# A change to a kernel

A Trainium2 kernel in Tile for eight cores. Each change is traced through the code before it is run; then its result is given, and at the end why.

## The inputs

From the reference program:

~~~python
kernel_name = 'mk_flamingo_gated_d1_seqx_r4_bbd7c3'
~~~

The reference program's inputs, by name, type and shape, before any split over the cores:

~~~text
x: bfloat16 [8, 256, 256]
ctx_1024: bfloat16 [8, 120, 256]
g_xattn: bfloat16 [1]
g_ffn: bfloat16 [1]
L0_xattn_Wq: bfloat16 [256, 256]
L0_xattn_bq: bfloat16 [256]
L0_xattn_Wk: bfloat16 [256, 256]
L0_xattn_bk: bfloat16 [256]
L0_xattn_Wv: bfloat16 [256, 256]
L0_xattn_bv: bfloat16 [256]
L0_ffn_router_w: bfloat16 [8, 256]
L0_ffn_gate_w: bfloat16 [8, 704, 256]
L0_ffn_up_w: bfloat16 [8, 704, 256]
L0_ffn_down_w: bfloat16 [8, 256, 704]
~~~

## The kernel

This version passes the check below.

~~~python
import concourse.bass as bass
import concourse.tile as tile
from concourse import mybir
from concourse.libnrt import PhysicalAddress, get_dma_mask_from_physical, logical_to_physical_core_id
BF = mybir.dt.bfloat16
F16 = mybir.dt.float16
F32 = mybir.dt.float32
ALU = mybir.AluOpType
ACT = mybir.ActivationFunctionType
AX = mybir.AxisListType
G = [list(range(8))]
CORES = ("core_a", "core_b", "hbm")
H, KV, I, E = 256, 120, 704, 8
A = 16
CAP = 2 * A
NS = E * CAP
SPINS1, SPINS2, SPINS3, SPINS4 = 1, 1, 4, 0
BIG = 4096.0
def input_shard_spec():
    return {
        "x": (CORES, None, None),
        "ctx_1024": (CORES, None, None),
        "L0_ffn_gate_w": (CORES, None, None),
        "L0_ffn_up_w": (CORES, None, None),
        "L0_ffn_down_w": (CORES, None, None),
    }
def kernel(tc: tile.TileContext, ins: dict, outs: list) -> None:
    nc = tc.nc
    pe, act, dve, pool, sp = nc.tensor, nc.scalar, nc.vector, nc.gpsimd, nc.sync
    out = outs[0]
    ET = mybir.EngineType
    order = {ET.PE, ET.Activation, ET.DVE, ET.Pool, ET.SP}
    with (
        tc.sbuf_pool(name="sb", bufs=1) as sb,
        tc.psum_pool(name="ps", bufs=1) as ps,
        tc.manual_schedule(engines=order),
    ):
        def st(shape, dt, name):
            return sb.tile(shape, dt, name=name)
        def pf(name):
            return ps.tile([128, 512], F32, name=name, tag="mm", bufs=6)
        def pb(name):
            return ps.tile([128, 1024], BF, name=name, tag="mm", bufs=6)
        disp = [st([128, E, 2 * CAP], BF, "disp%d" % t) for t in range(2)]
        yret = st([128, 2, 2, H], BF, "yret")
        gath = st([128, 2, 8, H], BF, "gath")
        idb = st([128, 128], BF, "idb")
        idf = st([128, 128], F32, "idf")
        oneb = st([128, 128], BF, "oneb")
        warm = st([128, 512], BF, "warm")
        epsb = st([128, 1], F32, "epsb")
        pool.memset(idb[:], 0.0)
        pool.affine_select(out=idb[:], in_=idb[:], pattern=[[1, 128]], compare_op=ALU.not_equal, fill=1.0, base=0, channel_multiplier=-1)
        with (
            tc.collective(replica_groups=G, shared_outs=[disp[0][:], disp[1][:], yret[:], gath[:]], sems=9) as cc,
        ):
            xs = st([128, 2, H], BF, "xs")
            cx = st([KV, H], BF, "cx")
            wq = st([128, 2, H], BF, "wq")
            wk = st([128, 2, H], BF, "wk")
            wv = st([128, 2, H], BF, "wv")
            wg = st([128, 5, H], BF, "wg")
            wu = st([128, 5, H], BF, "wu")
            wt = st([128, H], BF, "wt")
            wd = st([128, 2, I], BF, "wd")
            cb = st([128, 2, 2], BF, "cb")
            bk = st([128, 2], BF, "bk")
            bv = st([1, H], BF, "bv")
            wr = st([E, H], BF, "wr")
            gg = st([128, 2], BF, "gg")
            two = lambda t: t.rearrange("(t p) f -> p t f", p=128)
            col = lambda t: t.rearrange("(t p) -> p t", p=128)
            sp.dma_start(out=xs[:], in_=two(ins["x"][0]))
            act.dma_start(out=cx[:], in_=ins["ctx_1024"][0])
            sp.dma_start(out=wk[:], in_=two(ins["L0_xattn_Wk"][:]))
            act.dma_start(out=wq[:], in_=two(ins["L0_xattn_Wq"][:]))
            act.preload_act_table_set("natural_log_exp_and_others")
            sp.dma_start(out=bk[:], in_=col(ins["L0_xattn_bk"][:]))
            sp.dma_start(out=bv[:], in_=ins["L0_xattn_bv"][:].unsqueeze(0))
            sp.dma_start(out=wr[:], in_=ins["L0_ffn_router_w"][:])
            sp.dma_start(out=wv[:], in_=two(ins["L0_xattn_Wv"][:]))
            sp.dma_start(out=gg[:, 0:1], in_=ins["g_xattn"][:].unsqueeze(0).to_broadcast([128, 1]))
            sp.dma_start(out=gg[:, 1:2], in_=ins["g_ffn"][:].unsqueeze(0).to_broadcast([128, 1]))
            sp.dma_start(out=wg[:], in_=ins["L0_ffn_gate_w"][0, 0:640, :].rearrange("(t p) f -> p t f", p=128))
            sp.dma_start(out=wu[:], in_=ins["L0_ffn_up_w"][0, 0:640, :].rearrange("(t p) f -> p t f", p=128))
            sp.dma_start(out=wt[0:64, :], in_=ins["L0_ffn_up_w"][0, 640:704, :])
            sp.dma_start(out=wt[64:128, :], in_=ins["L0_ffn_gate_w"][0, 640:704, :])
            sp.dma_start(out=wd[:], in_=two(ins["L0_ffn_down_w"][0]))
            dve.memset(warm[:], 0.0)
            dve.memset(oneb[:], 1.0)
            dve.memset(idf[:], 0.0)
            dve.memset(epsb[:], 1e-5)
            a = st([128, 2, 6, NS], BF, "a")
            dT = st([128, 6, H], BF, "dT")
            dve.memset(a[64:128, :, 5, :], 0.0)
            dve.memset(dT[64:128, 5, :], 0.0)
            wrT = st([128, 2, E + 1], BF, "wrT")
            dve.memset(wrT[:, :, E], 1.0)
            tri = st([128, 128], BF, "tri")
            base_row = st([1, E], BF, "base_row")
            ttab = st([128, NS], F16, "ttab")
            tg = st([128, 2], F32, "tg")
            pool.affine_select(out=idf[:], in_=idf[:], pattern=[[1, 128]], compare_op=ALU.not_equal, fill=1.0, base=0, channel_multiplier=-1)
            pool.dma_start(out=cb[:, :, 1], in_=col(ins["L0_xattn_bq"][:]))
            pool.affine_select(out=tri[:], in_=oneb[:], pattern=[[1, 128]], compare_op=ALU.is_ge, fill=0.0, base=0, channel_multiplier=-1)
            pool.affine_select(out=tri[:], in_=tri[:], pattern=[[1, 128]], compare_op=ALU.not_equal, fill=-BIG, base=0, channel_multiplier=-1)
            pool.tensor_scalar(tg[:], gg[:], 20.0, -20.0, ALU.min, ALU.max)
            pool.iota(base_row[:], pattern=[[256, E]], base=int(BIG), channel_multiplier=0, allow_small_or_imprecise_dtypes=True)
            pool.iota(ttab[:].rearrange("p (j e a) -> p j e a", j=2, e=E), pattern=[[A, 2], [256, E], [1, A]], base=0, channel_multiplier=0, allow_small_or_imprecise_dtypes=True)
            x1_p = [ps.tile([128, 512], F32, name="x1_p%d" % t, tag="x1", bufs=2) for t in range(2)]
            spin_p = pf("spin_p")
            def spin(n):
                pe.matmul(spin_p[:, 0:n], lhsT=warm[:, 0:128], rhs=warm[:, 0:n], start=True, stop=True, skip_group_check=True)
            for i in range(4):
                spin(512)
            s6 = st([128, 2, 6], F32, "s6")
            mv1 = st([128, 2, 2], F32, "mv1")
            msd = st([128, 2, 2], F32, "msd")
            lnv = st([128, 2], F32, "lnv")
            rr = st([128, 2], F32, "rr")
            cT = st([128, 2, 128], BF, "cT")
            xT = st([128, 2, 256], BF, "xT")
            for ht in range(2):
                xT_p = pb("xT_p")
                for t in range(2):
                    pe.transpose(xT_p[:, t * 128:(t + 1) * 128], xs[:, t, ht * 128:(ht + 1) * 128], idb[:])
                act.copy(xT[:, ht, :], xT_p[:, 0:256])
            for t in range(2):
                dve.bn_stats(out=s6[:, t, :], in_=xs[:, t, :])
            cT_p = pb("cT_p")
            for ht in range(2):
                pe.transpose(cT_p[:, ht * 128: ht * 128 + KV], cx[:, ht * 128:(ht + 1) * 128], idb[0:KV, 0:KV])
            dve.tensor_copy(cT[:, :, 0:KV], cT_p[:, 0:256].rearrange("p (a b) -> p a b", a=2)[:, :, 0:KV])
            for t in range(2):
                dve.bn_aggr(out=mv1[:, t, :], in_=s6[:, t, :])
            act.activation(lnv[:], mv1[:, :, 1], ACT.Ln, bias=epsb[:], scale=1.0)
            act.activation(msd[:, :, 1], lnv[:], ACT.Exp, scale=0.5)
            act.activation(rr[:], lnv[:], ACT.Exp, scale=-0.5)
            dve.tensor_scalar(msd[:, :, 0], mv1[:, :, 0], -1.0, None, ALU.mult)
            spin(256)
            KT_p = pf("KT_p")
            for dt in range(2):
                for ht in range(2):
                    pe.matmul(KT_p[:, dt * 128: dt * 128 + KV], lhsT=wk[:, ht, dt * 128:(dt + 1) * 128], rhs=cT[:, ht, 0:KV], start=(ht == 0), stop=(ht == 1))
            KT = st([128, 2, 128], BF, "KT")
            dve.tensor_tensor(out=KT[:, :, 0:KV], in0=KT_p[:, 0:256].rearrange("p (a b) -> p a b", a=2)[:, :, 0:KV],
                              in1=bk[:].unsqueeze(2).to_broadcast([128, 2, KV]), op=ALU.add)
            cs_p = pf("cs_p")
            for dt in range(2):
                for ht in range(2):
                    pe.matmul(cs_p[:, dt:dt + 1], lhsT=wq[:, ht, dt * 128:(dt + 1) * 128], rhs=oneb[:, 0:1], start=(ht == 0), stop=(ht == 1))
            dve.tensor_copy(cb[:, :, 0], cs_p[:, 0:2])
            QT = st([128, 2, 256], BF, "QT")
            for dt in range(2):
                QT_p = pf("QT_p")
                for ht in range(2):
                    pe.matmul(QT_p[:, 0:256], lhsT=wq[:, ht, dt * 128:(dt + 1) * 128], rhs=xT[:, ht, :], start=(ht == 0), stop=(ht == 1))
                (dve.tensor_copy if dt else act.copy)(QT[:, dt, :], QT_p[:, 0:256])
            ms_p = pf("ms_p")
            for t in range(2):
                pe.transpose(ms_p[0:2, t * 128:(t + 1) * 128], msd[:, t, :], idf[:])
            msr = st([2, 256], F32, "msr")
            act.copy(msr[:], ms_p[0:2, 0:256])
            tgb = st([128, 2], F32, "tgb")
            act.activation(tg[:], tg[:], ACT.Exp, scale=2.0)
            pool.tensor_scalar(tg[:], tg[:], 1.0, None, ALU.add)
            sc_p = pf("sc_p")
            for dt in range(2):
                pe.matmul(sc_p[0:2, 0:KV], lhsT=cb[:, dt, :], rhs=KT[:, dt, 0:KV], start=(dt == 0), stop=(dt == 1))
            scr = st([2, 128], F32, "scr")
            dve.tensor_copy(scr[:, 0:KV], sc_p[0:2, 0:KV])
            wr_p = pb("wr_p")
            for ht in range(2):
                pe.transpose(wr_p[:, ht * E:(ht + 1) * E], wr[:, ht * 128:(ht + 1) * 128], idb[0:E, 0:E])
            wrR = st([128, 2, E], BF, "wrR")
            dve.tensor_copy(wrR[:].rearrange("p a b -> p (a b)"), wr_p[:, 0:2 * E])
            S_p = [pf("S_p%d" % t) for t in range(2)]
            for t in range(2):
                for dt in range(2):
                    pe.matmul(S_p[t][:, 0:KV], lhsT=QT[:, dt, t * 128:(t + 1) * 128], rhs=KT[:, dt, 0:KV], start=(dt == 0), stop=False)
            VT_p = pf("VT_p")
            VT = st([128, 2, 128], BF, "VT")
            vto = [VT_p[:, dt * 128: dt * 128 + KV] for dt in range(2)]
            for dt in range(2):
                for ht in range(2):
                    pe.matmul(vto[dt], lhsT=wv[:, ht, dt * 128:(dt + 1) * 128], rhs=cT[:, ht, 0:KV], start=(dt == 0 and ht == 0), stop=False, skip_group_check=True)
            for dt in range(2):
                pe.matmul(vto[dt], lhsT=bv[0:1, dt * 128:(dt + 1) * 128], rhs=oneb[0:1, 0:KV], start=False, stop=True, skip_group_check=True)
            dve.tensor_copy(VT[:, :, 0:KV], VT_p[:, 0:256].rearrange("p (a b) -> p a b", a=2)[:, :, 0:KV])
            dve.reciprocal(tg[:], tg[:])
            pool.tensor_scalar(tgb[:], tg[:], -2.0, 1.0, ALU.mult, ALU.add)
            pool.tensor_scalar(tgb[:, 0:1], tgb[:, 0:1], 1.0 / 16.0, None, ALU.mult)
            for t in range(2):
                pe.matmul(S_p[t][:, 0:KV], lhsT=msr[:, t * 128:(t + 1) * 128], rhs=scr[:, 0:KV], start=False, stop=True)
            ws_p = pf("ws_p")
            for ht in range(2):
                pe.matmul(ws_p[:, 0:E], lhsT=oneb[:], rhs=wrR[:, ht, :], start=(ht == 0), stop=(ht == 1))
            V_p = pf("V_p")
            V = st([KV, H], BF, "V")
            for ht in range(2):
                pe.matmul(V_p[0:KV, 0:H], lhsT=cT[:, ht, 0:KV], rhs=wv[:, ht, :], start=(ht == 0), stop=False)
            pe.matmul(V_p[0:KV, 0:H], lhsT=oneb[0:1, 0:KV], rhs=bv[:], start=False, stop=True)
            for t in range(2):
                pe.matmul(x1_p[t][:, 0:H], lhsT=idb[:], rhs=xs[:, t, :], start=True, stop=False, skip_group_check=True)
            for i in range(SPINS1):
                spin(512)
            def w_transposes(w, kt):
                w_p = pb("w_p")
                for it in range(5):
                    pe.transpose(w_p[:, it * 128:(it + 1) * 128], w[:, it, kt * 128:(kt + 1) * 128], idb[:])
                return w_p
            mx = st([128, 2], F32, "mx")
            nm = st([128, 2], F32, "nm")
            Pu = st([128, 2, 128], BF, "Pu")
            sm = st([128, 2], F32, "sm")
            rs = st([128, 2], F32, "rs")
            Pn = st([128, 2, 128], BF, "Pn")
            for t in range(2):
                dve.tensor_reduce(out=mx[:, t:t + 1], in_=S_p[t][:, 0:KV], axis=AX.X, op=ALU.max, negate=True)
                dve.tensor_mul(nm[:, t:t + 1], mx[:, t:t + 1], rr[:, t:t + 1])
                act.activation(Pu[:, t, 0:KV], S_p[t][:, 0:KV], ACT.Exp, bias=nm[:, t:t + 1], scale=rr[:, t:t + 1], accum_out=sm[:, t:t + 1])
            dve.scalar_tensor_tensor(out=wrT[:, :, 0:E], in0=ws_p[:, 0:E].unsqueeze(1).to_broadcast([128, 2, E]), scalar=-1.0 / H,
                                     in1=wrR[:], op0=ALU.mult, op1=ALU.add)
            for t in range(2):
                dve.reciprocal(rs[:, t:t + 1], sm[:, t:t + 1])
                dve.tensor_scalar(Pn[:, t, 0:KV], Pu[:, t, 0:KV], rs[:, t:t + 1], tgb[:, 0:1], ALU.mult, ALU.mult)
            act.copy(V[:], V_p[0:KV, 0:H])
            VW_p = pf("VW_p")
            for dt in range(2):
                pe.matmul(VW_p[0:KV, 0:E + 1], lhsT=VT[:, dt, 0:KV], rhs=wrT[:, dt, :], start=(dt == 0), stop=(dt == 1))
            VW = st([KV, E + 1], BF, "VW")
            act.copy(VW[:], VW_p[0:KV, 0:E + 1])
            lc_p = pf("lc_p")
            lg3 = lc_p[:, 0:2 * E + 2].rearrange("p (t e) -> p t e", t=2)
            cd3 = lc_p[:, 2 * E + 2:4 * E + 2].rearrange("p (t e) -> p t e", t=2)
            first = True
            for t in range(2):
                for ht in range(2):
                    pe.matmul(lg3[:, t, :], lhsT=xT[:, ht, t * 128:(t + 1) * 128], rhs=wrT[:, ht, :], start=first, stop=False, skip_group_check=True)
                    first = False
                pe.matmul(cd3[:, t, :], lhsT=oneb[0:1, :], rhs=base_row[:], start=False, stop=False, skip_group_check=True)
            gT = st([128, 2, 640], BF, "gT")
            uT = st([128, 2, 640], BF, "uT")
            tT = st([128, 2, 128], BF, "tT")
            PT = st([KV, 2, 128], BF, "PT")
            for t in range(2):
                PT_p = pb("PT_p")
                pe.transpose(PT_p[0:KV, 0:128], Pn[:, t, 0:KV], idb[:])
                dve.tensor_copy(PT[:, t, :], PT_p[0:KV, 0:128])
            gp0 = w_transposes(wg, 0)
            act.copy(gT[:, 0, :], gp0[:, 0:640])
            for i in range(SPINS4):
                spin(512)
            for t in range(2):
                pe.matmul(lg3[:, t, :], lhsT=PT[:, t, :], rhs=VW[:], start=False, stop=True, skip_group_check=True)
            for t in range(2):
                pe.matmul(x1_p[t][:, 0:H], lhsT=PT[:, t, :], rhs=V[:], start=False, stop=False, skip_group_check=True)
            gp1 = w_transposes(wg, 1)
            for i in range(SPINS2):
                spin(512)
            nm2 = st([128, 3], F32, "nm2")
            sq = st([128, H], F32, "sq")
            s62 = st([128, 6], F32, "s62")
            mv2 = st([128, 2, 2], F32, "mv2")
            lnv2 = st([128, 2], F32, "lnv2")
            r2 = st([128, 2], F32, "r2")
            lmax = st([128, 2], F32, "lmax")
            oh = st([128, 2, E], BF, "oh")
            slot = st([128, 2], F32, "slot")
            x1c = st([128, 2, H], BF, "x1c")
            P = st([128, 2, NS], BF, "P")
            P01 = st([128, 2, NS], BF, "P01")
            dve.tensor_scalar(nm2[:, 0:2], lg3[:, :, E], -1.0 / H, None, ALU.mult)
            dve.tensor_scalar(nm2[:, 2:3], lg3[:, 1, E:E + 1], -1.0 / (16 * H), None, ALU.mult)
            dve.tensor_reduce(out=lmax[:], in_=lg3[:, :, 0:E], axis=AX.X, op=ALU.max)
            dve.bn_stats(out=s62[:], in_=x1_p[0][:, 0:H])
            dve.tensor_tensor(out=oh[:], in0=lg3[:, :, 0:E], in1=lmax[:].unsqueeze(2).to_broadcast([128, 2, E]), op=ALU.is_equal)
            dve.bn_aggr(out=mv2[:, 0, :], in_=s62[:])
            act.activation(sq[:], x1_p[1][:, 0:H], ACT.Square, scale=1.0 / 16, bias=nm2[:, 2:3], accum_out=mv2[:, 1, 1:2])
            act.activation(x1c[:, 0, :], x1_p[0][:, 0:H], ACT.Identity, bias=nm2[:, 0:1])
            act.activation(lnv2[:], mv2[:, :, 1], ACT.Ln, bias=epsb[:], scale=1.0)
            act.activation(r2[:], lnv2[:], ACT.Exp, scale=-0.5)
            for t in range(2):
                pe.matmul(cd3[:, t, :], lhsT=tri[:], rhs=oh[:, t, :], start=False, stop=True, skip_group_check=True)
            dve.tensor_reduce(out=slot[:], in_=cd3, axis=AX.X, op=ALU.min)
            dve.tensor_scalar(x1c[:, 1, :], x1_p[1][:, 0:H], nm2[:, 1:2], None, ALU.add)
            for t in range(2):
                dve.tensor_scalar(P[:, t, :], ttab[:], slot[:, t:t + 1], r2[:, t:t + 1], ALU.is_equal, ALU.mult)
            for i in range(SPINS3):
                spin(512)
            xsend = [st([128, E, 2, CAP], BF, "xsend%d" % t) for t in range(2)]
            inc = []
            for t in range(2):
                for ht in range(2):
                    xe_p = pf("xe_p")
                    pe.matmul(xe_p[:, 0:NS], lhsT=x1c[:, t, ht * 128:(ht + 1) * 128], rhs=P[:, t, :], start=True, stop=True)
                    src = xe_p[:, 0:NS].rearrange("p (j e a) -> p j e a", j=2, e=E)
                    dst = xsend[t][:, :, ht, :].rearrange("p e (j a) -> p j e a", j=2)
                    (dve.tensor_copy if ht else act.copy)(dst, src)
                inc.append(cc.remote_dma_broadcast_einops(
                    disp[t][:], xsend[t][:].rearrange("p e a c -> p e (a c)"), remote_sem=cc.sems[t], rearrange="R p S f -> S p R f"))
            for t in range(2):
                pool.tensor_scalar(P01[:, t, :], ttab[:], slot[:, t:t + 1], None, ALU.is_equal)
            act.preload_act_table_set("silu_and_others")
            dve.tensor_copy(gT[:, 1, :], gp1[:, 0:640])
            tp = pb("tp")
            for kt in range(2):
                pe.transpose(tp[:, kt * 128:(kt + 1) * 128], wt[:, kt * 128:(kt + 1) * 128], idb[:])
            dve.tensor_copy(tT[:].rearrange("p a b -> p (a b)"), tp[:, 0:256])
            for kt in range(2):
                up = w_transposes(wu, kt)
                dve.tensor_copy(uT[:, kt, :], up[:, 0:640])
            dp = []
            for half in range(2):
                w_p = pb("w_p")
                dp.append(w_p)
                for q in range(3):
                    it = half * 3 + q
                    n = 128 if it < 5 else 64
                    for ht in range(2):
                        pe.transpose(w_p[0:n, (q * 2 + ht) * 128:(q * 2 + ht + 1) * 128], wd[:, ht, it * 128: it * 128 + n], idb[:])
            ysend = st([128, 2, 2, H], BF, "ysend")
            PTr = st([128, 2, 2, 128], BF, "PTr")
            y_p = {}
            def up_stage(t, its):
                rhs = [disp[t][:].rearrange("p s (k j a) -> p k j s a", k=2, j=2)[:, kt] for kt in range(2)]
                for it in its:
                    g_p = pf("g_p")
                    sg = sb.tile([128, NS], F32, name="sg", tag="sg", bufs=3)
                    if it == 5:
                        for kt in range(2):
                            pe.matmul(g_p[:, 0:NS], lhsT=tT[:, kt, :], rhs=rhs[kt], start=(kt == 0), stop=(kt == 1))
                        act.activation(sg[0:64, :], g_p[64:128, 0:NS], ACT.Silu)
                        dve.tensor_mul(a[0:64, t, 5, :], sg[0:64, :], g_p[0:64, 0:NS])
                    else:
                        u_p = pf("u_p")
                        for (o, wT) in ((g_p, gT), (u_p, uT)):
                            for kt in range(2):
                                pe.matmul(o[:, 0:NS], lhsT=wT[:, kt, it * 128:(it + 1) * 128], rhs=rhs[kt], start=(kt == 0), stop=(kt == 1))
                        act.activation(sg[:], g_p[:, 0:NS], ACT.Silu)
                        dve.tensor_mul(a[:, t, it, :], sg[:], u_p[:, 0:NS])
            def down_stage(t, j, its):
                if its[0] == 5:
                    y_p[t, j] = pf("y_p")
                for it in its:
                    pe.matmul(y_p[t, j][:, 0:H], lhsT=a[:, t, it, j * 128:(j + 1) * 128], rhs=dT[:, it, :], start=(it == 5), stop=(it == 4))
                if its[-1] == 4:
                    if j:
                        act.activation(ysend[:, t, j, :], y_p[t, j][:, 0:H], ACT.Copy, scale=tgb[:, 1:2])
                    else:
                        dve.tensor_scalar(ysend[:, t, j, :], y_p[t, j][:, 0:H], tgb[:, 1:2], None, ALU.mult)
            def send_y(t, j0, j1, sem):
                return cc.remote_dma_broadcast_einops(
                    yret[:, t, j0:j1, :], ysend[:, t, j0:j1, :], remote_sem=cc.sems[sem], rearrange="R (S a) j f -> S (R a) j f")
            fin = [st([128, H], BF, "fin%d" % t) for t in range(2)]
            def combine(t, js):
                for j in js:
                    pe.matmul(x1_p[t][:, 0:H], lhsT=PTr[:, t, j, :], rhs=yret[:, t, j, :], start=False, stop=(j == 1), skip_group_check=True)
                if js[-1] == 1:
                    act.copy(fin[t][:], x1_p[t][:, 0:H])
            def gather(t):
                for arm in tc.SwitchCoreId([ET.Pool, ET.SP], n=128):
                    r = arm.logical % 8
                    root = logical_to_physical_core_id(arm.logical - r)
                    me = arm.pa.phys
                    pa = PhysicalAddress.from_phys(root)
                    mask = get_dma_mask_from_physical(me, root) if me != root else 0xFFFF
                    cc.remote_dma(gath[:, t, r, :], fin[t][:],
                                  remote_sem=cc.sems[5 + t], local_sem=cc.sems[7 + t], pid=pa.pnc, routing_id=pa.rid, dma_engine_mask=mask)
                    if t == 1:
                        for u in range(2):
                            cc.wait_inc(cc.sems[7 + u], bin(mask).count("1"), acquire_for_writing=[fin[u][:]], block_collective=True)
                    if r == 0:
                        tot = 16 + sum(
                            bin(get_dma_mask_from_physical(logical_to_physical_core_id(arm.logical + q), me)).count("1") for q in range(1, 8))
                        cc.wait_inc(cc.sems[5 + t], tot, acquire=[gath[:, t]])
                        sp.dma_start(out=out.rearrange("r (t p) f -> p t r f", p=128)[:, t], in_=gath[:, t])
            def pt_stage(t):
                pt_p = pb("pt_p")
                for j in range(2):
                    pe.transpose(pt_p[:, j * 128:(j + 1) * 128], P01[:, t, j * 128:(j + 1) * 128], idb[:])
                act.copy(PTr[:, t].rearrange("p a b -> p (a b)"), pt_p[:, 0:256])
            cc.wait_inc(cc.sems[0], inc[0], acquire=[disp[0][:]])
            dve.tensor_copy(dT[:, 3:5, :].rearrange("p a b -> p (a b)"), dp[1][:, 0:512])
            dve.tensor_copy(dT[0:64, 5, :], dp[1][0:64, 512:768])
            up_stage(0, (5, 0, 1))
            act.copy(dT[:, 0:3, :].rearrange("p a b -> p (a b)"), dp[0][:, 0:768])
            up_stage(0, (2, 3))
            up_stage(0, (4,))
            cc.wait_inc(cc.sems[1], inc[1], acquire=[disp[1][:]])
            up_stage(1, (5,))
            down_stage(0, 0, (5, 0, 1, 2, 3))
            down_stage(0, 1, (5, 0, 1, 2, 3))
            down_stage(0, 0, (4,))
            down_stage(0, 1, (4,))
            inc_y0 = send_y(0, 0, 2, 2)
            up_stage(1, (0, 1))
            pt_stage(0)
            up_stage(1, (2, 3, 4))
            cc.wait_inc(cc.sems[2], inc_y0, acquire=[yret[:, 0]])
            combine(0, (0, 1))
            gather(0)
            down_stage(1, 0, (5, 0, 1, 2, 3, 4))
            inc_y1 = [send_y(1, 0, 1, 3)]
            down_stage(1, 1, (5, 0, 1, 2, 3, 4))
            inc_y1.append(send_y(1, 1, 2, 4))
            pt_stage(1)
            for j in range(2):
                cc.wait_inc(cc.sems[3 + j], inc_y1[j], acquire=[yret[:, 1, j, :]])
                combine(1, (j,))
            gather(1)
~~~

## The check

Each version is built for the chip and then run in the instruction-level simulator with its race detector on. The run must end, and the outputs must be finite and agree with the reference within bounds. A version can fail by a data race, a semaphore race, a deadlock, NaN or inf, wrong values, a read of memory that it has not written, or a refusal by the build. The simulator fills memory that was never written with NaN and refuses most reads of bytes that still belong to an earlier tile. Tile gives a tile its slot at its first write; tiles of one tag take their slots in the order in which the code first writes them, while other ready work may be reordered; a deadlock over slots is found when the kernel is built.

## Change 1, to the kernel above

~~~diff
--- before.py
+++ after.py
@@ -20,9 +20,6 @@
     return {
         "x": (CORES, None, None),
         "ctx_1024": (CORES, None, None),
-        "L0_ffn_gate_w": (CORES, None, None),
-        "L0_ffn_up_w": (CORES, None, None),
-        "L0_ffn_down_w": (CORES, None, None),
     }
 def kernel(tc: tile.TileContext, ins: dict, outs: list) -> None:
     nc = tc.nc
@@ -81,11 +78,14 @@
             sp.dma_start(out=wv[:], in_=two(ins["L0_xattn_Wv"][:]))
             sp.dma_start(out=gg[:, 0:1], in_=ins["g_xattn"][:].unsqueeze(0).to_broadcast([128, 1]))
             sp.dma_start(out=gg[:, 1:2], in_=ins["g_ffn"][:].unsqueeze(0).to_broadcast([128, 1]))
-            sp.dma_start(out=wg[:], in_=ins["L0_ffn_gate_w"][0, 0:640, :].rearrange("(t p) f -> p t f", p=128))
-            sp.dma_start(out=wu[:], in_=ins["L0_ffn_up_w"][0, 0:640, :].rearrange("(t p) f -> p t f", p=128))
-            sp.dma_start(out=wt[0:64, :], in_=ins["L0_ffn_up_w"][0, 640:704, :])
-            sp.dma_start(out=wt[64:128, :], in_=ins["L0_ffn_gate_w"][0, 640:704, :])
-            sp.dma_start(out=wd[:], in_=two(ins["L0_ffn_down_w"][0]))
+            def load_expert(e, wg, wu, wt, wd):
+                g, u, d = (ins["L0_ffn_%s_w" % n][bass.ds(e, 1)].rearrange("e a b -> (e a) b") for n in ("gate", "up", "down"))
+                sp.dma_start(out=wg[:], in_=g[0:640, :].rearrange("(t p) f -> p t f", p=128))
+                sp.dma_start(out=wu[:], in_=u[0:640, :].rearrange("(t p) f -> p t f", p=128))
+                sp.dma_start(out=wt[0:64, :], in_=u[640:704, :])
+                sp.dma_start(out=wt[64:128, :], in_=g[640:704, :])
+                sp.dma_start(out=wd[:], in_=two(d))
+            load_expert(sp.partition_id(), wg, wu, wt, wd)
             dve.memset(warm[:], 0.0)
             dve.memset(oneb[:], 1.0)
             dve.memset(idf[:], 0.0)
@@ -204,8 +204,8 @@
                 pe.matmul(x1_p[t][:, 0:H], lhsT=idb[:], rhs=xs[:, t, :], start=True, stop=False, skip_group_check=True)
             for i in range(SPINS1):
                 spin(512)
-            def w_transposes(w, kt):
-                w_p = pb("w_p")
+            def w_transposes(w, kt, w_p=None):
+                w_p = w_p or pb("w_p")
                 for it in range(5):
                     pe.transpose(w_p[:, it * 128:(it + 1) * 128], w[:, it, kt * 128:(kt + 1) * 128], idb[:])
                 return w_p
@@ -282,10 +282,16 @@
             act.activation(r2[:], lnv2[:], ACT.Exp, scale=-0.5)
             for t in range(2):
                 pe.matmul(cd3[:, t, :], lhsT=tri[:], rhs=oh[:, t, :], start=False, stop=True, skip_group_check=True)
+            ct3 = lc_p[:, 4 * E + 2:6 * E + 2]
+            pe.matmul(ct3, lhsT=oneb[:], rhs=oh[:].rearrange("p t e -> p (t e)"), start=False, stop=True, skip_group_check=True)
             dve.tensor_reduce(out=slot[:], in_=cd3, axis=AX.X, op=ALU.min)
+            cmax = st([128, 1], F32, "cmax")
+            full = st([128, 1], mybir.dt.int32, "full")
+            dve.tensor_reduce(out=cmax[:], in_=ct3, axis=AX.X, op=ALU.max)
             dve.tensor_scalar(x1c[:, 1, :], x1_p[1][:, 0:H], nm2[:, 1:2], None, ALU.add)
             for t in range(2):
                 dve.tensor_scalar(P[:, t, :], ttab[:], slot[:, t:t + 1], r2[:, t:t + 1], ALU.is_equal, ALU.mult)
+            dve.tensor_scalar(full[:], cmax[:], float(CAP), None, ALU.is_gt)
             for i in range(SPINS3):
                 spin(512)
             xsend = [st([128, E, 2, CAP], BF, "xsend%d" % t) for t in range(2)]
@@ -319,6 +325,75 @@
                     n = 128 if it < 5 else 64
                     for ht in range(2):
                         pe.transpose(w_p[0:n, (q * 2 + ht) * 128:(q * 2 + ht + 1) * 128], wd[:, ht, it * 128: it * 128 + n], idb[:])
+            fg = st([128, 5, H], BF, "fg")
+            fu = st([128, 5, H], BF, "fu")
+            ft = st([128, H], BF, "ft")
+            fd = st([128, 2, I], BF, "fd")
+            fgT = st([128, 2, 640], BF, "fgT")
+            fuT = st([128, 2, 640], BF, "fuT")
+            ftT = st([128, 2, 128], BF, "ftT")
+            fdT = st([128, 6, H], BF, "fdT")
+            fa = st([128, 6, 256], BF, "fa")
+            fsg = st([128, 256], F32, "fsg")
+            xnT = st([128, 2, 256], BF, "xnT")
+            dg = st([128, 128], BF, "dg")
+            ebase = st([128, E], F32, "ebase")
+            msk = st([128, 2, E], F32, "msk")
+            mlo = st([128, E], F32, "mlo")
+            fy = st([128, H], BF, "fy")
+            over = nc.values_load(full[0:1, 0:1], engines=(ET.PE, ET.Activation, ET.DVE, ET.SP, ET.Pool), min_val=0, max_val=1)
+            with tc.If(over != 0, preferred_fallthrough_block=False):
+                fw = pb("fw")
+                fp = [pf("fp%d" % t) for t in range(2)]
+                pool.iota(ebase[:], pattern=[[256, E]], base=0, channel_multiplier=0, allow_small_or_imprecise_dtypes=True)
+                dve.memset(fa[64:128, 5, :], 0.0)
+                dve.memset(fdT[64:128, 5, :], 0.0)
+                for t in range(2):
+                    dve.tensor_scalar(mlo[:], ebase[:], -1.0, slot[:, t:t + 1], ALU.mult, ALU.add)
+                    dve.tensor_scalar(msk[:, t, :], mlo[:], float(CAP), None, ALU.is_ge)
+                    dve.tensor_scalar(mlo[:], mlo[:], 256.0, tgb[:, 1:2], ALU.is_lt, ALU.mult)
+                    dve.tensor_mul(msk[:, t, :], msk[:, t, :], mlo[:])
+                    dve.tensor_scalar(dg[:], idb[:], r2[:, t:t + 1], None, ALU.mult)
+                    for ht in range(2):
+                        xt_p = fp[ht]
+                        pe.matmul(xt_p[:, 0:128], lhsT=x1c[:, t, ht * 128:(ht + 1) * 128], rhs=dg[:], start=True, stop=True)
+                        dve.tensor_copy(xnT[:, ht, t * 128:(t + 1) * 128], xt_p[:, 0:128])
+                with tc.For_i(0, E, 1) as e:
+                    load_expert(e, fg, fu, ft, fd)
+                    for kt in range(2):
+                        for (w, wT) in ((fg, fgT), (fu, fuT)):
+                            w_p = w_transposes(w, kt, fw)
+                            dve.tensor_copy(wT[:, kt, :], w_p[:, 0:640])
+                    w_p = fw
+                    for kt in range(2):
+                        pe.transpose(w_p[:, kt * 128:(kt + 1) * 128], ft[:, kt * 128:(kt + 1) * 128], idb[:])
+                    dve.tensor_copy(ftT[:].rearrange("p a b -> p (a b)"), w_p[:, 0:256])
+                    for it in range(6):
+                        n = 128 if it < 5 else 64
+                        w_p = fw
+                        for ht in range(2):
+                            pe.transpose(w_p[0:n, ht * 128:(ht + 1) * 128], fd[:, ht, it * 128: it * 128 + n], idb[:])
+                        dve.tensor_copy(fdT[0:n, it, :], w_p[0:n, 0:256])
+                    for it in range(6):
+                        g_p = fp[0]
+                        if it == 5:
+                            for kt in range(2):
+                                pe.matmul(g_p[:, 0:256], lhsT=ftT[:, kt, :], rhs=xnT[:, kt, :], start=(kt == 0), stop=(kt == 1))
+                            act.activation(fsg[0:64, :], g_p[64:128, 0:256], ACT.Silu)
+                            dve.tensor_mul(fa[0:64, 5, :], fsg[0:64, :], g_p[0:64, 0:256])
+                        else:
+                            u_p = fp[1]
+                            for (o, wT) in ((g_p, fgT), (u_p, fuT)):
+                                for kt in range(2):
+                                    pe.matmul(o[:, 0:256], lhsT=wT[:, kt, it * 128:(it + 1) * 128], rhs=xnT[:, kt, :], start=(kt == 0), stop=(kt == 1))
+                            act.activation(fsg[:], g_p[:, 0:256], ACT.Silu)
+                            dve.tensor_mul(fa[:, it, :], fsg[:], u_p[:, 0:256])
+                    for t in range(2):
+                        fy_p = fp[t]
+                        for it in range(6):
+                            pe.matmul(fy_p[:, 0:H], lhsT=fa[:, it, t * 128:(t + 1) * 128], rhs=fdT[:, it, :], start=(it == 0), stop=(it == 5))
+                        dve.tensor_scalar(fy[:], fy_p[:, 0:H], msk[:, t, bass.ds(e, 1)], None, ALU.mult)
+                        pe.matmul(x1_p[t][:, 0:H], lhsT=idb[:], rhs=fy[:], start=False, stop=False, skip_group_check=True)
             ysend = st([128, 2, 2, H], BF, "ysend")
             PTr = st([128, 2, 2, 128], BF, "PTr")
             y_p = {}
~~~

### Trace

1. The diff in order.
 - Spec: three FFN weights leave `input_shard_spec`, so each core sees all of `[E, ...]`.
 - `load_expert`: five SP DMAs with a `bass.ds(e, 1)` DRAM offset, first with `sp.partition_id()`.
 - `w_transposes`: optional PSUM tile argument.
 - `ct3`: columns 34..49 of `lc_p`; new `cmax`, `full`.
 - New SBUF tiles `fg` ... `fy`; `nc.values_load` on five engines.
 - `tc.If` with `fw`, `fp0`, `fp1` (tag "mm") and a `tc.For_i(0, E, 1)` that adds into `x1_p[t]`. No collective semaphore and no wait is altered.

2. Weight loading. Before, `ins["L0_ffn_gate_w"][0, 0:640, :]` was the shard's only expert. `ds(e,1)` gives [1,704,256], `(e a) b` gives [704,256], and `g[0:640]` and `g[640:704]` cover the same rows as before. `d` is [256,704] and `two(d)` is [128,2,704], which matches `wd`. Unlisted weights such as `L0_xattn_Wk` are already used whole, so an unlisted tensor is replicated. Does partition id equal the shard index? The shard axes are the ordered `CORES`, and the eight cores form one group. The mapping itself is not printed, but an id in 0..7 is in range for E = 8.

3. The count. `lc_p` uses `lg3` at 0..17 (2E+2 = 18), `cd3` at 18..33 and `ct3` at 34..49: disjoint, in one bank. The first `lg3` matmul has `start=first`, which clears the written bits of the whole bank. `ct3` has `start=False`; its bits are clear at that point, so it overwrites. The Trainium skill's PSUM page states this rule: a matmul without the clearing flag overwrites where the bit is clear. All 128 partitions are written with `oneb[:]`, [128,128], as lhsT, and `oh` flattened to 16 columns as rhs. Each partition therefore holds the same 16 counts.

4. Could the PE write of `ct3` meet the DVE read of `cd3` in the same bank? Program order is `cd3` matmuls, `ct3` matmul, then `dve.tensor_reduce(out=slot...)`. Both engines touch `lc_p`, and Tile serializes a same-bank pair of two engines within a tensor, so the reduce waits for `ct3`. The `cmax` read follows on DVE with no later PE write to `lc_p`. No conflict here.

5. The condition. `full` is int32 from `cmax > 32`, value 0 or 1. `values_load` reads `full[0:1, 0:1]` after DVE wrote all of `full`, and Tile generates that wait. The range 0..1 fits. Cores may differ in `over`; is there a peer operation inside the If? None: no `cc` call lies inside. A core that skips it waits at `cc.sems[1]` or later for data that the slower core still sends. The slow core's first exchange was issued before the If, and its second follows it. No cycle.

6. PSUM slots. Six "mm" banks plus two "x1" banks make eight. At the If, `dp[0]` and `dp[1]` are live, because `dT` is copied later. `lc_p` has its last read at `cmax`; `spin_p` has its last write at SPINS3; `gp1`, `tp`, both `up` and the `xe_p` tiles are all copied before the If. Inside come `fp0`, `fp1` and `fw`: 2 + 3 = 5 of 6. `fw` gets its first write inside the loop, at `w_transposes(fg, 0, fw)`. One slot is still free, and all earlier holders other than `dp[0]` and `dp[1]` are released by instructions already issued before the If. No slot cycle appears.

7. Overflow mask. `slot` is 256·e + rank, since `tri` gives −4096 on the diagonal, ones before it, and `base_row` adds 4096 + 256e. For token expert 3, rank 40, slot = 808. At e = 3, `mlo` = 40: ≥ 32 and < 256, so `msk` = gate. At e = 2, 296 fails `is_lt 256`. At e = 4, −216 fails `is_ge`. Rank 31 fails `is_ge 32`, and `ttab` covers 16j + a = 0..31. So the sent tokens and the recomputed tokens partition the set; nothing is doubled.

8. Normalised input. `dg` is `idb` times `r2`. `xt_p[h, tok]` = x1c[tok,h]·r2[tok], and `xnT[:, ht, t*128:...]` gets all 256 columns over t = 0, 1. `x1c` and `r2` are final before the If, as the `xe_p` matmuls and `P` already use them.

9. Loop, e = 0. Five loads fill `fg`, `fu`, `ft`, `fd`. `fw` is filled and copied four times (640 of 1024 columns, one 2 KiB bank). Then `ftT` is copied, then six `fdT` pieces: it = 5 transposes 64 columns into partitions 0..63, and `fdT[64:128, 5]` was set to zero before the loop. `fa[64:128, 5]` likewise. The it = 5 FFN reads `g_p[64:128]` for gate and `g_p[0:64]` for up, matching `ft`'s halves. Each reuse of `fw`, `fp[0]`, `fp[1]` and `fsg` is a RAW/WAR pair that Tile tracks.

10. Output in the loop. For t = 0, `fp[0]` is written as `fy_p` with `start=(it == 0)`, after the last `g_p` was read by Silu. DVE multiplies into `fy`, and PE adds it to `x1_p[0]` with `start=False`. Those columns were written earlier, so it accumulates. For t = 1, `fp[1]` serves and `fy` is rewritten after the first add. Middle trip e = 4: SP overwrites `fg` only after the previous transposes, since the back edge is a full barrier. Last trip e = 7: `msk[:, t, bass.ds(7,1)]` is the last column, in bounds.

11. Could the back edge's semaphore reset disturb the in-flight exchange of `xsend`? The reset is of the loop's own Tile semaphores after a drain; the exchange signals `cc.sems[0]` and `[1]`, and its waits stand after the If. How the builder joins the two is not printed, so no fault can be read from it.

12. Operands. `mlo`, `msk`, `cmax` are F32 in SBUF; `tensor_mul(fsg, u_p)` has one PSUM input; Pool touches only `ebase` and `full`, both in SBUF. `ACT.Silu` follows `preload_act_table_set("silu_and_others")`. New SBUF adds about 25 KiB per partition, and the old tiles are far below the limit. If the branch is not taken, no later line reads `fg`..`fy`, so nothing unwritten is read.

13. Weighing. No certain fault was found. The riskiest new access is the accumulation into `x1_p[t]` under runtime control flow; `start=False` after the written `idb` matmul closes it for values, and Tile's dependency on `x1_p` closes it for order. Residual risk lies in builder behaviour for dynamic slices and for a loop beside a live collective. The forecast is a pass.

Verdict before the run: it passes the check (chance of passing: 73 in 100).

### Result

The version passed the check.

## Why change 1 passed

A near version deadlocked:

~~~text
concourse.bass_interp.DeadlockException: Deadlock detected!
Tile xt_p_467 (needed by I-458, BassTileConditionalBlock from kernel.py::345) is waiting for a slot of tag 'mm' of pool 'ps' (bufs=6); only 2 of that tag's slots are held (by w_p_414, w_p_421), but this control-flow block can't start until as many are free as its body uses.
If the tiles on a line above must be live at the same time, raise bufs= for their tag or give some of them another tag.
Core 0, ins I-624, InstRemoteWaitInc from kernel.py::456 deadlocked waiting for instruction I-458, BassTileConditionalBlock from kernel.py::345 to start in instruction I-624
[cut]
~~~

From that version to this one:

~~~diff
--- before.py
+++ after.py
@@ -205,6 +205,6 @@
             for i in range(SPINS1):
                 spin(512)
-            def w_transposes(w, kt):
-                w_p = pb("w_p")
+            def w_transposes(w, kt, w_p=None):
+                w_p = w_p or pb("w_p")
                 for it in range(5):
                     pe.transpose(w_p[:, it * 128:(it + 1) * 128], w[:, it, kt * 128:(kt + 1) * 128], idb[:])
@@ -344,4 +344,6 @@
             over = nc.values_load(full[0:1, 0:1], engines=(ET.PE, ET.Activation, ET.DVE, ET.SP, ET.Pool), min_val=0, max_val=1)
             with tc.If(over != 0, preferred_fallthrough_block=False):
+                fw = pb("fw")
+                fp = [pf("fp%d" % t) for t in range(2)]
                 pool.iota(ebase[:], pattern=[[256, E]], base=0, channel_multiplier=0, allow_small_or_imprecise_dtypes=True)
                 dve.memset(fa[64:128, 5, :], 0.0)
@@ -354,5 +356,5 @@
                     dve.tensor_scalar(dg[:], idb[:], r2[:, t:t + 1], None, ALU.mult)
                     for ht in range(2):
-                        xt_p = pf("xt_p")
+                        xt_p = fp[ht]
                         pe.matmul(xt_p[:, 0:128], lhsT=x1c[:, t, ht * 128:(ht + 1) * 128], rhs=dg[:], start=True, stop=True)
                         dve.tensor_copy(xnT[:, ht, t * 128:(t + 1) * 128], xt_p[:, 0:128])
@@ -361,7 +363,7 @@
                     for kt in range(2):
                         for (w, wT) in ((fg, fgT), (fu, fuT)):
-                            w_p = w_transposes(w, kt)
+                            w_p = w_transposes(w, kt, fw)
                             dve.tensor_copy(wT[:, kt, :], w_p[:, 0:640])
-                    w_p = pb("w_p")
+                    w_p = fw
                     for kt in range(2):
                         pe.transpose(w_p[:, kt * 128:(kt + 1) * 128], ft[:, kt * 128:(kt + 1) * 128], idb[:])
@@ -369,10 +371,10 @@
                     for it in range(6):
                         n = 128 if it < 5 else 64
-                        w_p = pb("w_p")
+                        w_p = fw
                         for ht in range(2):
                             pe.transpose(w_p[0:n, ht * 128:(ht + 1) * 128], fd[:, ht, it * 128: it * 128 + n], idb[:])
                         dve.tensor_copy(fdT[0:n, it, :], w_p[0:n, 0:256])
                     for it in range(6):
-                        g_p = pf("g_p")
+                        g_p = fp[0]
                         if it == 5:
                             for kt in range(2):
@@ -381,5 +383,5 @@
                             dve.tensor_mul(fa[0:64, 5, :], fsg[0:64, :], g_p[0:64, 0:256])
                         else:
-                            u_p = pf("u_p")
+                            u_p = fp[1]
                             for (o, wT) in ((g_p, fgT), (u_p, fuT)):
                                 for kt in range(2):
@@ -388,5 +390,5 @@
                             dve.tensor_mul(fa[:, it, :], fsg[:], u_p[:, 0:256])
                     for t in range(2):
-                        fy_p = pf("fy_p")
+                        fy_p = fp[t]
                         for it in range(6):
                             pe.matmul(fy_p[:, 0:H], lhsT=fa[:, it, t * 128:(t + 1) * 128], rhs=fdT[:, it, :], start=(it == 0), stop=(it == 5))
~~~

The easiest place to break is the slot count of tag `mm` (`bufs=6`) at the `tc.If`. Two tiles cross it: the two `w_p` tiles in `dp`, written before it and copied into `dT` only after it (`dp[1][:, 0:512]`, `dp[0][:, 0:768]`).

The near version's message names two holders, `w_p_414` and `w_p_421`; the tiles in `dp` are the only two `w_p` tiles written before the block whose copies come after it. It also states the deciding rule: the block "can't start until as many are free as its body uses". Four were free.

That body called `pf` or `pb` afresh for each `xt_p`, `w_p`, `g_p`, `u_p` and `fy_p`, 28 calls when unrolled in Python over one loop body. As the block could not start with four slots free, its need exceeded four, although the message prints no figure. The holders could only be released by copies standing behind the block, so the block waited for ever, and I-624, an `InstRemoteWaitInc`, waited for the block.

Here `fw = pb("fw")` and `fp = [pf("fp%d" % t) for t in range(2)]` make three tiles, and every former call reuses them. Two held plus three needed is five of six. Reuse is ordered by Tile's dependency tracking.

Whether the check's inputs took the branch is not printed, so its arithmetic may not have run.

On a chip. No chip run of this version is shown, and a pass in the simulator leaves that open.

The trace in hindsight. Step 6 decided it: 2 + 3 = 5 of 6 slots, the very count the near version failed. It did not state the block's all-at-once rule, which only the message gives.

Step 5 is false in "waits at cc.sems[1] or later for data that the slower core still sends": both `disp` broadcasts, on `cc.sems[0]` and `cc.sems[1]`, are issued before the If. The first data sent after it is `yret`, on `cc.sems[2]`. Nor does a core stop at one of these `cc.wait_inc` lines: by default the line only declares the count, and this core's later accesses of the acquired buffer wait for it.

Step 10 is incomplete in "after the last `g_p` was read by Silu": the last reader is `dve.tensor_mul(fa[0:64, 5, :], fsg[0:64, :], g_p[0:64, 0:256])`.

Step 12 is false in "about 25 KiB": the new tiles total 23,176 bytes per partition before padding, 22.6 KiB.

Steps 2 and 11 left core mapping and reset unseen; the pass settles the mapping for this check, but not a taken loop's reset.

To carry over. When a change adds a Tile conditional block that allocates from a shared PSUM tag while tiles of that tag that its body does not use are held across the block, count those tiles plus the tiles its body uses against `bufs`, since the message shows that the block starts only when as many slots are free as its body uses.
